# A change to a kernel

A Trainium2 kernel in raw Bass. Each change is traced through the code before it is run; then its result is given, and at the end why.

## The inputs

From the reference program:

~~~python
kernel_name = 'mk_flamingo_gated_d4_seqx_r4_ddd3a8'
~~~

The reference program's inputs, by name, type and shape:

~~~text
x: float32 [4, 512, 256]
ctx_512: float32 [4, 64, 128]
g_xattn: float32 [4]
g_ffn: float32 [4]
L0_xattn_Wk: float32 [256, 256]
L0_xattn_bk: float32 [256]
L0_xattn_Wq: float32 [256, 256]
L0_xattn_bq: float32 [256]
L0_xattn_Wv: float32 [256, 256]
L0_xattn_bv: float32 [256]
L0_xattn_Wck: float32 [128, 256]
L0_xattn_bck: float32 [256]
L0_xattn_Wcq: float32 [256, 256]
L0_xattn_bcq: float32 [256]
L0_xattn_Wcv: float32 [128, 256]
L0_xattn_bcv: float32 [256]
L0_xattn_Wp: float32 [256, 256]
L0_xattn_bp: float32 [256]
L0_ffn_W_fc: float32 [1024, 256]
L0_ffn_b_fc: float32 [1024]
L0_ffn_A_fc: float32 [16, 256]
L0_ffn_B_fc: float32 [1024, 16]
L0_ffn_W_proj: float32 [256, 1024]
L0_ffn_b_proj: float32 [256]
L0_ffn_A_proj: float32 [16, 1024]
L0_ffn_B_proj: float32 [256, 16]
L1_xattn_Wq: float32 [256, 256]
L1_xattn_Wkv: float32 [512, 128]
L1_xattn_Wo: float32 [256, 256]
L1_ffn_W_in: float32 [256, 1024]
L1_ffn_b_in: float32 [1024]
L1_ffn_W_out: float32 [1024, 256]
L1_ffn_b_out: float32 [256]
L2_xattn_Wq: float32 [256, 256]
L2_xattn_bq: float32 [256]
L2_xattn_Wk: float32 [128, 256]
L2_xattn_bk: float32 [256]
L2_xattn_Wv: float32 [128, 256]
L2_xattn_bv: float32 [256]
L2_ffn_w_g: float32 [256, 8]
L2_ffn_c_fc: float32 [8, 256, 1024]
L2_ffn_c_proj: float32 [8, 1024, 256]
L3_xattn_ln1_g: float32 [256]
L3_xattn_ln1_b: float32 [256]
L3_xattn_ln2_g: float32 [256]
L3_xattn_ln2_b: float32 [256]
L3_xattn_a1_wq: float32 [16, 256, 32]
L3_xattn_a1_wk: float32 [16, 256, 32]
L3_xattn_a1_wv: float32 [16, 256, 32]
L3_xattn_a1_li1_w: float32 [512, 256]
L3_xattn_a1_li1_b: float32 [256]
L3_xattn_a1_lnx_g: float32 [256]
L3_xattn_a1_lnx_b: float32 [256]
L3_xattn_a1_lny_g: float32 [256]
L3_xattn_a1_lny_b: float32 [256]
L3_xattn_a1_ln3_g: float32 [256]
L3_xattn_a1_ln3_b: float32 [256]
L3_xattn_a1_li2_w: float32 [256, 1024]
L3_xattn_a1_li2_b: float32 [1024]
L3_xattn_a1_li3_w: float32 [1024, 256]
L3_xattn_a1_li3_b: float32 [256]
L3_xattn_a2_wq: float32 [16, 256, 32]
L3_xattn_a2_wk: float32 [16, 128, 32]
L3_xattn_a2_wv: float32 [16, 128, 32]
L3_xattn_a2_li1_w: float32 [512, 256]
L3_xattn_a2_li1_b: float32 [256]
L3_xattn_a2_lnx_g: float32 [256]
L3_xattn_a2_lnx_b: float32 [256]
L3_xattn_a2_lny_g: float32 [128]
L3_xattn_a2_lny_b: float32 [128]
L3_xattn_a2_ln3_g: float32 [256]
L3_xattn_a2_ln3_b: float32 [256]
L3_xattn_a2_li2_w: float32 [256, 1024]
L3_xattn_a2_li2_b: float32 [1024]
L3_xattn_a2_li3_w: float32 [1024, 256]
L3_xattn_a2_li3_b: float32 [256]
L3_ffn_gate_w: float32 [16, 256]
L3_ffn_gate_bias: float32 [16]
L3_ffn_gate_proj: float32 [16, 352, 256]
L3_ffn_up_proj: float32 [16, 352, 256]
L3_ffn_down_proj: float32 [16, 256, 352]
L3_ffn_shared_gate_w: float32 [704, 256]
L3_ffn_shared_up_w: float32 [704, 256]
L3_ffn_shared_down_w: float32 [256, 704]
~~~

## The kernel

This version passes the check below. Parts that the changes do not touch are left out, as marked.

~~~python
import concourse.bass as bass
from concourse import mybir
from contextlib import ExitStack
F32 = mybir.dt.float32
U32 = mybir.dt.uint32
BF16 = mybir.dt.bfloat16
ALU = mybir.AluOpType
ACT = mybir.ActivationFunctionType
AX, AXY = mybir.AxisListType.X, mybir.AxisListType.XY
RMAX = bass.bass_isa.ReduceOp.max
P = 128
B, T, C = 4, 512, 256
QT = T // P
NT = B * QT
KC = C // P
TC, CC = 64, 128
H = 16
FF = 4 * C
FC = FF // P
D0, D3 = 16, 32
SLOT = 32
G = H * SLOT // P
# ... lines 23 to 25 left out
E3, I3 = 16, 352
NX3 = E3 + 2
IC3 = [128, 128, 96]
EPS = 1e-5
# ... lines 30 to 37 stand in the diff
    "w2a": dict(wq=2 * 256, wk=256, wv=256, bq=2, bk=2, wg=2 * E2),
    "w3a": dict(wq=2 * 512, wk=2 * 512, wv=2 * 512, li1=4 * 256, li2=2 * FF, li3=FC * 256,
                xg=2, xb=2, yg=2, yb=2, g3=2, b3=2, bh=FC),
    "w3b": dict(wq=2 * 512, wk=512, wv=512, li1=4 * 256, li2=2 * FF, li3=FC * 256,
                xg=2, xb=2, yg=1, yb=1, g3=2, b3=2, bh=FC),
    "w3g": dict(gw=2 * E3),
}
ROWS = ["b0v", "b0cv", "b0p", "b0proj", "b1out", "b2v", "ln1g", "ln1b", "ln2g", "ln2b",
# ... lines 46 to 54 left out
def width(pack):
    return sum(PACKS[pack].values())
def program(nc, x_in, ctxT_in, ctx_in, gates_in, packs_in, lora_in, rows_in, e2_in, e3_in,
            slots2, yslots2, slots3, yslots3, out):
    ctx = ExitStack()
    with ctx:
        def sems(stage, names):
# ... lines 62 to 68 stand in the diff
                   ("xn", QT * C), ("xT", KC * T), ("yT", KC * T), ("Pr", 2 * 1024), ("PT", 2 * 1024),
                   ("kv", 10368), ("wa", width("w0a") + width("w0f") + width("w1a")), ("wf", 2 * 2048 + FC)]
        for name, n in regions:
            LAY[name] = (at, n)
            at += n
        arena = ctx.enter_context(nc.sbuf_tensor("arena", [P, at], F32))
        slot_of3 = ctx.enter_context(nc.sbuf_tensor("slot_of3", [P, TOPK3 * NT], U32))
        weight_row3 = ctx.enter_context(nc.sbuf_tensor("weight_row3", [P, NB3], U32))
        batch_row3 = ctx.enter_context(nc.sbuf_tensor("batch_row3", [P, 3], U32))
        batch_u = ctx.enter_context(nc.sbuf_tensor("batch_u", [P, NB3], U32))
        lane_u = ctx.enter_context(nc.sbuf_tensor("lane_u", [P, 1], U32))
        row_of2 = ctx.enter_context(nc.sbuf_tensor("row_of2", [P, 2 * NT], U32))
        spare_u = ctx.enter_context(nc.sbuf_tensor("spare_u", [P, 2 * NT], U32))
        slot_of2 = ctx.enter_context(nc.sbuf_tensor("slot_of2", [P, 2 * NT], U32))
        ident16 = ctx.enter_context(nc.sbuf_tensor("ident16", [P, P], BF16))
        causal16 = ctx.enter_context(nc.sbuf_tensor("causal16", [P, P], BF16))
        zeros = ctx.enter_context(nc.sbuf_tensor("zeros", [P, C], F32))
        def region(name, off=0, n=None):
            a, size = LAY[name]
            n = size - off if n is None else n
            assert off + n <= at - a
            return arena[:, a + off:a + off + n]
        def view(name, pattern, start=0, cols=None, **k):
            return region(name, start, cols).rearrange(pattern, **k)
        PS = ctx.enter_context(nc.psum_tensor("PS", [P, 8, 512], F32))
# ... lines 94 to 96 left out
        ident = region("ident")
        ones = region("ones")
# ... lines 99 to 101 left out
        xT = view("xT", "p (k n) -> p k n", k=KC)
# ... lines 103 to 105 left out
        qT = view("qT", "p (k n) -> p k n", n=T)
        kT = view("kT", "p (k n) -> p k n", n=T)
# ... lines 108 to 111 left out
        row = {n: region("rows", i * C, C) for i, n in enumerate(ROWS)}
# ... lines 113 to 130 left out
        def kv_views(name, off, d):
            nch = H * d // P
# ... lines 133 to 145 left out
        def scratch(n):
            so[0] += n
            assert so[0] <= LAY["small"][1], so[0]
            return small[:, so[0] - n:so[0]]
        stats = scratch(QT * 6)
        mv = scratch(QT * 2)
        rstd = scratch(QT)
        varp = scratch(QT)
        nmax = scratch(64)
        rsum = scratch(64)
        rrec = scratch(64)
# ... lines 157 to 163 stand in the diff
        aw = scratch(3 * 16)
# ... lines 165 to 171 stand in the diff
        J_D, J_E, J_F, J_G, J_H = 12, 16, 20, 24, 40
        class Chain:
            def __init__(self, eng, sem, base=0, it=None, per=0):
                self.eng, self.sem, self.base, self.it, self.per, self.n = eng, sem, base, it, per, 0
# ... lines 176 to 183 left out
            def link(self, ins):
                self.wait(self.mark(ins))
            def close(self):
                assert self.it is None or self.n == self.per, f"{self.sem}: {self.n} steps, {self.per} said"
            def after(self, iterations=1):
                return self.base + self.n * iterations
        def dve_stats(src, tiles):
            nc.vector.memset(carrier, 0.0)
            for t in tiles:
                last = nc.vector.bn_stats(stats[:, 6 * t:6 * t + 6], src(t))
            return last
        def dve_norm(ch, it, src, dst, n=QT, first=0):
# ... lines 196 to 198 left out
            for t in range(n):
                last = v.bn_aggr(mv[:, 2 * t:2 * t + 2], stats[:, 6 * t:6 * t + 6])
# ... lines 201 to 203 left out
            for t in range(n):
                last = v.tensor_scalar(dst(t), src(t), mv[:, 2 * t:2 * t + 1], rstd[:, t:t + 1],
# ... lines 206 to 210 left out
        def pe_to_features(src, nchunk, bank0):
            last = []
# ... lines 213 to 224 left out
        def pe_context(pe, s, kv, wk, wv, kT_src, vdup, ready):
# ... lines 226 to 229 left out
            for b in range(B):
                nc.tensor.matmul(PS[:, 4 + b, 0:H * kv["d"]], vdup(b), wv, start=True, stop=True).then_inc(s["kv_psum"], 1)
        def dve_context(v, s, kv, inmask, bk, bv, tmp, ch):
            hc = P // kv["d"]
            for c in range(kv["nch"]):
# ... lines 235 to 240 left out
                for b in range(B):
                    nc.vector.tensor_tensor(
                        kv["k"][:, c, b, :].rearrange("p (h n) -> p h n", h=hc),
                        src[:, b * TC:(b + 1) * TC].unsqueeze(1).to_broadcast([P, hc, TC]),
                        inmask.unsqueeze(2).to_broadcast([P, hc, TC]), ALU.mult).then_inc(s["kv_ready"], 1)
            for b in range(B):
                v.wait_ge(s["kv_psum"], kv["nch"] + b + 1)
# ... lines 248 to 254 left out
                for j in range(2):
                    nc.vector.tensor_scalar(
                        vb[:, :, j, 0:kv["d"]],
                        src.rearrange("p (r j e) -> p r j e", j=2, e=kv["d"])[:, :, j, :],
                        half[:, j:j + 1], None, ALU.mult).then_inc(s["kv_ready"], 1)
# ... lines 260 to 262 left out
        half = region("in64")
# ... lines 264 to 268 left out
        def widths(t, causal):
            return (list(range(t + 1)), (t + 1) * P) if causal else (list(range(t, QT)), T)
        def span(kt, causal):
            return (kt * P, T) if causal else (0, (kt + 1) * P)
        def turned(kt, causal):
            lo, hi = span(kt, causal)
            n = (hi - lo) // P
            return BYLEN[n].rearrange("p (h q) -> p h q", h=4)
        def per_chunk(cfg):
# ... lines 278 to 286 stand in the diff
        def ring_of(cfg):
            ring, at_step = [], []
            for g, t in STEPS:
                mine = []
                for i, kt in enumerate(widths(t, cfg["causal"])[0]):
                    masked = not cfg["causal"] and kt == t
                    mine.append((len(ring), "d" if masked or i % 2 == 0 else "a", kt))
# ... lines 294 to 301 left out
        def upto(e, ring, r):
# ... lines 303 to 320 left out
        def pe_self(pe, s, it, j, cfg):
# ... lines 322 to 333 left out
                        ins = nc.tensor.matmul(PS[:, 6 + i % 2, 0:nv], cfg["xkv"][:, k, c * P:(c + 1) * P],
                                               cfg["wv"][:, k * nv:(k + 1) * nv], start=k == 0, stop=k == KC - 1)
# ... lines 336 to 343 left out
            def free_bank(r):
                if r >= 3:
                    if ring[r - 3] == "a":
                        pe.wait_ge(s["pT_act"], tally(cfg, it, "pT_act", upto("a", ring, r - 3)))
                    else:
                        pe.wait_ge(s["pT_dve"], tally(cfg, it, "pT_dve", upto("d", ring, r - 3)))
            for n in range(len(STEPS) + 1):
# ... lines 351 to 362 stand in the diff
                    if cfg["causal"]:
                        for hh in range(4):
                            nc.tensor.matmul(PS[:, hh, t * P:w], ident16[:, :], causal16[:, :], start=False, stop=True
                                             ).then_inc(s["scores"], 1)
                if n >= 1:
# ... lines 368 to 377 left out
                    if t == QT - 1:
                        last = mine[-1][0]
                        pe.wait_ge(s["pT_act"], tally(cfg, it, "pT_act", upto("a", ring, last)))
                        pe.wait_ge(s["pT_dve"], tally(cfg, it, "pT_dve", upto("d", ring, last)))
                        c, p = chunk_of(cfg, g)
                        if p == 0 and c >= 1:
                            pe.wait_ge(s["raw"], tally(cfg, it, "raw", c))
                        order = range(QT) if cfg["causal"] else range(QT - 1, -1, -1)
# ... lines 386 to 392 stand in the diff
                        ins.then_inc(s["av"], 1)
                        r, c = out_
                        free_bank(r)
                        pe.wait_ge(s["rrec"], tally(cfg, it, "rrec", c + 1))
                        for t in range(QT):
                            ins = nc.tensor.transpose(PS[:, 4 + r % 3, t * P:(t + 1) * P],
                                                      cfg["shares"][:, t * P:(t + 1) * P], ident)
                        ins.then_inc(s["pT_psum"], 1)
        def turn_copy(cfg, r, kt, t):
            lo, _ = span(kt, cfg["causal"])
            return (turned(kt, cfg["causal"])[:, :, t * P - lo:(t + 1) * P - lo],
                    PS[:, 4 + r % 3, :].rearrange("p (h q) -> p h q", h=4))
        def act_self(act, s, it, j, cfg):
# ... lines 406 to 413 left out
            def exp(n, hh):
                g, t = STEPS[n]
                w = widths(t, cfg["causal"])[1]
                m = n * 4 + hh
# ... lines 418 to 424 stand in the diff
                t = STEPS[n][1]
                mine = [x for x in at_step[n][0] if x[1] == "a"]
                for r, _, kt in mine[first:first + count]:
                    act.wait_ge(s["pT_psum"], tally(cfg, it, "pT_psum", r + 1))
                    to, of = turn_copy(cfg, r, kt, t)
                    nc.scalar.activation(to, of, ACT.Copy).then_inc(s["pT_act"], 1)
            for n in range(len(STEPS) + 1):
                for half in range(2):
# ... lines 433 to 437 left out
                if n >= 1 and at_step[n - 1][1] is not None:
                    c = at_step[n - 1][1][1]
                    act.wait_ge(s["av"], tally(cfg, it, "av", c + 1))
                    nc.scalar.activation(qT[:, c, :], PS[:, 7, :], ACT.Copy).then_inc(s["raw"], 1)
        def dve_self(v, s, it, j, cfg):
# ... lines 443 to 456 left out
            def turn(n, first, count):
                t = STEPS[n][1]
                mine = [x for x in at_step[n][0] if x[1] == "d"]
                for r, _, kt in mine[first:first + count]:
                    v.wait_ge(s["pT_psum"], tally(cfg, it, "pT_psum", r + 1))
                    to, of = turn_copy(cfg, r, kt, t)
                    if not cfg["causal"] and kt == t:
                        ins = nc.vector.tensor_tensor(to, of, region("later").unsqueeze(1).to_broadcast([P, 4, P]),
                                                      ALU.mult)
# ... lines 466 to 494 left out
        def pe_cross(pe, s, it, j, b, cfg):
# ... lines 496 to 498 left out
            for c in range(kv["nch"]):
                if c >= 2:
                    pe.wait_ge(s["q"], it * 4 + (c - 1) * (4 // kv["nch"]))
                for k in range(KC):
                    ins = nc.tensor.matmul(PS[:, 6 + c % 2, :], cfg["wq"][:, k * H * kv["d"] + c * P:k * H * kv["d"] + (c + 1) * P],
                                           xT[:, k, :], start=k == 0, stop=k == KC - 1)
                ins.then_inc(s["q_psum"], 4 // kv["nch"])
            pe.wait_ge(s["q"], it * 4 + 4)
            def scores(t):
                if t >= 2:
                    pe.wait_ge(s["shifted"], it * QT + t - 1)
                per = (P // kv["d"]) * TC
                for c in range(kv["nch"]):
                    bank, col = divmod(c * per, 512)
# ... lines 513 to 519 left out
            for t in range(QT):
# ... lines 521 to 533 left out
                for r in range(H // 2):
                    col = (r % 4) * 2 * (kv["d"] + 1)
# ... lines 536 to 540 left out
        def act_cross(act, s, it, j, b, cfg):
# ... lines 542 to 544 left out
            def exp(t):
                act.wait_ge(s["shifted"], it * QT + t + 1)
# ... lines 547 to 556 left out
        def dve_cross(v, s, it, j, b, cfg, ch):
# ... lines 558 to 561 left out
            for c in range(kv["nch"]):
                v.wait_ge(s["q_psum"], it * 4 + (c + 1) * (4 // kv["nch"]))
                if cfg["bq"] is not None:
                    nc.vector.tensor_scalar(cfg["q"][:, c, :], PS[:, 6 + c % 2, :], cfg["bq"][:, c:c + 1], cfg["scale"],
                                            ALU.add, ALU.mult).then_inc(s["q"], 4 // kv["nch"])
                else:
                    nc.vector.tensor_scalar(cfg["q"][:, c, :], PS[:, 6 + c % 2, :], cfg["scale"], None, ALU.mult
                                            ).then_inc(s["q"], 4 // kv["nch"])
            def shift(t):
# ... lines 571 to 576 left out
                nc.vector.tensor_tensor(
                    region("Pr", (t % 2) * 1024, 1024).rearrange("p (a h n) -> p a h n", a=2, n=TC), sc,
                    mx.rearrange("p (a h) -> p a h", a=2).unsqueeze(3).to_broadcast([P, 2, H // 2, TC]), ALU.subtract
                    ).then_inc(s["shifted"], 1)
# ... lines 581 to 593 left out
        def pe_turn_y(pe, s, it, cfg, y_wait):
            nch = cfg["nch"]
            y_wait()
            for c in range(nch):
                if c >= 2:
                    pe.wait_ge(s[("yT_even", "yT_odd")[c % 2]], it * 2 + (c // 2) * (4 // nch))
# ... lines 600 to 602 left out
                ins.then_inc(s["yT_psum"], 4 // nch)
            pe.wait_ge(s["yT_even"], it * 2 + 2)
            pe.wait_ge(s["yT_odd"], it * 2 + 2)
        def pe_out(s, cfg):
            nch = cfg["nch"]
# ... lines 608 to 613 left out
        def act_yT(act, s, it, cfg):
            for c in range(0, cfg["nch"], 2):
                act.wait_ge(s["yT_psum"], it * 4 + (c + 1) * (4 // cfg["nch"]))
                nc.scalar.activation(qT[:, c, :], PS[:, 6, :], ACT.Copy).then_inc(s["yT_even"], 4 // cfg["nch"])
        def dve_yT(v, s, it, cfg):
            for c in range(1, cfg["nch"], 2):
                v.wait_ge(s["yT_psum"], it * 4 + (c + 1) * (4 // cfg["nch"]))
                nc.vector.tensor_copy(qT[:, c, :], PS[:, 7, :]).then_inc(s["yT_odd"], 4 // cfg["nch"])
# ... lines 622 to 626 left out
        def dve_residual(v, s, it, b, bank0, gate, bias, ch, src=None):
# ... lines 628 to 657 left out
        def act_ffn(act, s, it, j, cfg):
            act.wait_ge(xf["xT_psum"], XT(j))
            cfg["copy_x_act"]()
            for f in range(FC):
                act.wait_ge(s["h_psum"], it * FC + f + 1)
                nc.scalar.activation(hT[:, f, :], PS[:, f % 4, :], ACT.Gelu, bias=cfg["b1"][:, f:f + 1]).then_inc(s["h"], 1)
# ... lines 664 to 684 left out
        def plain_copy_act():
            nc.scalar.activation(xT[:, 0, :], PS[:, 6, :], ACT.Copy).then_inc(xf["xT_act"], 1)
        def plain_copy_dve():
            nc.vector.tensor_copy(xT[:, 1, :], PS[:, 7, :]).then_inc(xf["xT_dve"], 1)
        def XT(j):
            return j * KC + KC
        def scaled_copies(g, bb, g2=None, b2=None):
            def a():
                ins = nc.scalar.activation(xT[:, 0, :], PS[:, 6, :], ACT.Identity, bias=bb[:, 0:1], scale=g[:, 0:1])
                if g2 is not None:
                    ins = nc.scalar.activation(xT2[:, 0, :], PS[:, 6, :], ACT.Identity, bias=b2[:, 0:1],
                                               scale=g2[:, 0:1])
                ins.then_inc(xf["xT_act"], 1)
            def d():
                ins = nc.vector.tensor_scalar(xT[:, 1, :], PS[:, 7, :], g[:, 1:2], bb[:, 1:2], ALU.mult, ALU.add)
                if g2 is not None:
                    ins = nc.vector.tensor_scalar(xT2[:, 1, :], PS[:, 7, :], g2[:, 1:2], b2[:, 1:2],
                                                  ALU.mult, ALU.add)
# ... lines 703 to 736 stand in the diff
        c0o = dict(nch=2, y=y0, wo=w0["wp"])
        c0f = dict(w1=w0f["wfc"], w2=w0f["wproj"], b1=w0f["bfc"],
                  copy_x_act=plain_copy_act, copy_x_dve=plain_copy_dve)
        c1c = dict(kv=kv1, norm=True, wq=w1["wq"], bq=None, scale=D0 ** -0.5, y=y0, q=qT,
                  copy_x_act=plain_copy_act, copy_x_dve=plain_copy_dve)
        c1o = dict(nch=2, y=y0, wo=w1["wo"])
        s0k, s1k = sems("kv0", "kv_psum kv_ready"), sems("kv1", "kv_psum kv_ready")
        ss, sc_, so_, sf = (sems("self", SELF_SEMS), sems("cross", CROSS_SEMS), sems("outproj", OUT_SEMS),
                            sems("ffn", FFN_SEMS))
        sq = sems("quant", "lora_psum folded amax all w1scale w1")
        gate_ready = sems("gate", "ready")["ready"]
        dve_step = sems("dve", "step")["step"]
        done = sems("done", "stages")["stages"]
        STAGE = {n: i + 1 for i, n in enumerate("l01 l1ffn l2a route2 l2moe l3a route3".split())}
        sd = sems("l1ffn", "win_psum win_act win_dve amax amax_all scale xq_act xq h_psum h hq_act hq out_psum "
# ... lines 752 to 758 left out
        def pe_l1ffn(pe):
# ... lines 760 to 771 left out
            with pe.Fori(0, B) as b:
                pe.wait_ge(s["xq"], b + 1)
# ... lines 774 to 834 left out
        def dve_l1ffn(v, base):
            s = sd
            v.memset(scratch(1), 0.0).then_inc(s["h"], 4)
# ... lines 838 to 852 left out
            with v.Fori(0, B) as b:
# ... lines 854 to 857 left out
                nc.vector.tensor_scalar(x, x, -32768.0, ax[:, 10:11], ALU.max, ALU.mult).then_inc(s["xq"], 1)
# ... lines 859 to 889 left out
            v.memset(scratch(1), 0.0).then_inc(done, 1)
            return ch.after()
        s2 = sems("l2a", "kv_psum kv q_psum q vb scores shifted probs pT_psum pT heads")
# ... lines 893 to 896 left out
        p2, pT2 = region("Pr", 0, QT * TC), region("PT", 0, QT * TC)
        def pe_l2a(pe):
            s = s2
            pe.wait_ge(ld["w2a"], 16)
            pe.wait_ge(done, STAGE["l1ffn"])
            for c in range(KC):
                nc.tensor.matmul(PS[:, c, 0:B * TC], w2["wk"][:, c * P:(c + 1) * P], ctxT, start=True, stop=True
                                 ).then_inc(s["kv_psum"], 1)
            for b in range(B):
                nc.tensor.matmul(PS[:, 4 + b, 0:C], ctxdup[:, b].rearrange("p j n -> p (j n)"), w2["wv"],
                                 start=True, stop=True).then_inc(s["kv_psum"], 1)
# ... lines 908 to 912 left out
                        ins = nc.tensor.matmul(PS[:, 6 + c, :], w2["wq"][:, k * C + c * P:k * C + (c + 1) * P],
                                               xT[:, k, :], start=k == 0, stop=k == KC - 1)
# ... lines 915 to 932 left out
        def act_l2a(act):
            s = s2
            with act.Fori(0, B) as b:
                act.wait_ge(xf["xT_psum"], XT(b + J_E))
                plain_copy_act()
                act.wait_ge(s["shifted"], b + 1)
                nc.scalar.activation(p2, p2, ACT.Exp).then_inc(s["probs"], 1)
                act.wait_ge(s["pT_psum"], b + 1)
                nc.scalar.activation(pT2, PS[:, 1, 0:2 * P], ACT.Copy).then_inc(s["pT"], 1)
        def dve_l2a(v, base):
# ... lines 943 to 945 left out
                nc.vector.tensor_scalar(k2T[:, c, :], PS[:, c, 0:B * TC], w2["bk"][:, c:c + 1], None, ALU.add
                                        ).then_inc(s["kv"], 1)
# ... lines 948 to 955 left out
            def batch_row(b, ch, last=False):
# ... lines 957 to 961 left out
                    nc.vector.tensor_scalar(qT[:, c, :], PS[:, 6 + c, :], w2["bq"][:, c:c + 1], None, ALU.add
                                            ).then_inc(s["q"], 1)
# ... lines 964 to 966 left out
                nc.vector.tensor_tensor(p2.rearrange("p (t n) -> p t n", t=QT), sc,
                                        nmax[:, 0:QT].unsqueeze(2).to_broadcast([P, QT, TC]), ALU.subtract
                                        ).then_inc(s["shifted"], 1)
# ... lines 970 to 988 left out
            v.memset(scratch(1), 0.0).then_inc(done, 1)
# ... lines 990 to 1056 left out
        def dve_rank(ch, val, rank, e, n=NT):
# ... lines 1058 to 1077 left out
        def dve_route2(v, base):
# ... lines 1079 to 1085 left out
            masks = temp(2 * NT * E2)
# ... lines 1087 to 1108 left out
            step, cur = 1, 0
            while step < nseg:
# ... lines 1111 to 1113 left out
                step, cur = 2 * step, 1 - cur
# ... lines 1115 to 1121 left out
            spare = temp(nseg)
# ... lines 1123 to 1134 left out
            V.tensor_copy(slot_of2[:, :], slot).then_inc(s["slots"], 1)
            ch.link(V.tensor_scalar(spare, slot, float(S2), None, ALU.min))
            V.tensor_copy(row_of2[:, :], spare).then_inc(s["slots"], 1)
# ... lines 1138 to 1144 left out
        def dve_route3(v, base):
# ... lines 1146 to 1178 left out
            wk = wcomb[:, 0:TOPK3 * NT].rearrange("p (k t) -> p k t", k=TOPK3)
# ... lines 1180 to 1190 left out
            step, cur = 1, 0
            while step < NT:
# ... lines 1193 to 1195 left out
                step, cur = 2 * step, 1 - cur
# ... lines 1197 to 1200 left out
            slots = ST3 * P
# ... lines 1202 to 1207 left out
            step, cur = 1, 0
            while step < E3:
# ... lines 1210 to 1212 left out
                step, cur = 2 * step, 1 - cur
# ... lines 1214 to 1221 left out
            V.tensor_copy(slot_of3[:, :], slot).then_inc(s["slots"], 1)
# ... lines 1223 to 1231 left out
            V.tensor_copy(weight_row3[:, :], row_).then_inc(s["slots"], 1)
# ... lines 1233 to 1271 left out
        def sp_moe2(sp):
# ... lines 1273 to 1278 left out
            def rows(e):
# ... lines 1280 to 1383 left out
        def pool_scatter2(pool):
# ... lines 1385 to 1388 left out
            for k in range(2):
                for t in range(NT):
                    at_ = bass.IndirectOffsetOnAxis(ap=slot_of2[:, k * NT + t:k * NT + t + 1], axis=0)
                    nc.gpsimd.indirect_dma_start(out=slots2, out_offset=at_, in_=XN[:, t, :], in_offset=None
                                                 ).then_inc(s["scattered"], 16)
        def pool_moe2(pool):
# ... lines 1395 to 1403 left out
            for q in range(2):
                for k in range(2):
                    for t in range(q * NT // 2, (q + 1) * NT // 2):
                        at_ = bass.IndirectOffsetOnAxis(ap=row_of2[:, k * NT + t:k * NT + t + 1], axis=0)
# ... lines 1408 to 1467 left out
        def sp_moe3(sp):
            s = s3m
            def rows(j, i):
# ... lines 1471 to 1478 left out
        def pe_moe3(pe):
# ... lines 1480 to 1488 left out
            def batch(jj, i, last=False):
                j = jj * 3 + i
                pe.wait_ge(s[f"w{i}"], jj * 16 + 16)
                pe.wait_ge(s["xT"], j + 1)
# ... lines 1493 to 1526 left out
        def dve_moe3(v):
            s = s3m
            def rows_copy(j, i):
                v.wait_ge(s["xT_psum"], j + 1)
                nc.vector.tensor_copy(xsT3[i].rearrange("p k n -> p (k n)"), PS[:, 6, :]).then_inc(s["xT"], 1)
# ... lines 1532 to 1565 left out
        carrier3 = scratch(1)
        def pool_moe3(pool):
            s = s3m
            def weights(j, i):
# ... lines 1570 to 1572 left out
                at_ = bass.IndirectOffsetOnAxis(ap=batch_row3[:, i:i + 1], axis=0)
                nc.gpsimd.indirect_dma_start(out=wbuf3[i], out_offset=None, in_=e3_in.rearrange("e p n -> (e p) n"),
                                             in_offset=at_).then_inc(s[f"w{i}"], 16)
# ... lines 1576 to 1579 left out
            pool.wait_ge(s["slots"], 2)
            for i in range(3):
                weights(i, i)
            pool.wait_ge(ld["zeroed"], 48)
            pool.wait_ge(xf["xn_ready"], J_H + B)
            for k in range(TOPK3):
                for t in range(NT):
                    at_ = bass.IndirectOffsetOnAxis(ap=slot_of3[:, k * NT + t:k * NT + t + 1], axis=0)
# ... lines 1588 to 1597 left out
            for q in range(B):
                for k in range(TOPK3):
                    for t in range(q * QT, (q + 1) * QT):
                        at_ = bass.IndirectOffsetOnAxis(ap=slot_of3[:, k * NT + t:k * NT + t + 1], axis=0)
                        nc.gpsimd.indirect_dma_start(out=yk3[:, k, t, :], out_offset=None, in_=yslots3, in_offset=at_
                                                     ).then_inc(s[f"gathered{q}"], 16)
        s3k = sems("kv3", "tok xT_psum xT kv_psum kv_ready")
        ca, cd = scaled_copies(w3["xg"], w3["xb"], w3["yg"], w3["yb"])
        c3s = dict(after=c0s, nq=4, nch=4, d=D3, causal=False, wq=w3["wq"], wk=w3["wk"], wv=w3["wv"], xq=xT, xkv=xT2,
                   evac=dict(q="d", k="a", v="d"), dve_q=q3_on_dve, act_k=k3_on_act, dve_v=v3_on_dve,
                   values=value3, shares=region("xT", 0, T), copy_x_act=ca, copy_x_dve=cd)
# ... lines 1609 to 1619 left out
        def pe_context3(pe):
            pe.wait_ge(ld["w3b"], 16)
# ... lines 1622 to 1625 left out
            pe_context(pe, s3k, kv3, w3b["wk"], w3b["wv"], ctx3.rearrange("p (b j n) -> p b j n", b=B, j=2)[:, :, 0, :],
                       lambda b: ctx3[:, b * P:(b + 1) * P], lambda: pe.wait_ge(s3k["xT"], 1))
            pe.wait_ge(s3k["kv_ready"], kv_count(kv3))
        def dve_context3(v, base):
            ch = Chain(v, dve_step, base)
            v.wait_ge(ld["ctx3"], 16)
            dve_norm(ch, N_CTX, lambda t: ctok[:, t, :], lambda t: xn[:, t, 0:CC]).then_inc(s3k["tok"], 1)
            v.wait_ge(s3k["xT_psum"], 1)
            v.wait_ge(ld["w3b"], 16)
            nc.vector.tensor_scalar(ctx3, PS[:, 0, :], w3b["yg"][:, 0:1], w3b["yb"][:, 0:1], ALU.mult, ALU.add
                                    ).then_inc(s3k["xT"], 1)
# ... lines 1637 to 1652 left out
        def dve_l3a(v, base):
            of = lambda z: (lambda t: z[:, t, :])
            def first_norms(b, ch):
# ... lines 1656 to 1659 left out
                dve_norm(ch, nb + 1, of(x1), of(xn)).then_inc(xf["xn_ready"], 1)
            def batch_row(b, ch, last=False):
# ... lines 1662 to 1664 left out
                dve_norm(ch, nb + 2, of(xo), of(xn), first=2).then_inc(xf["xn_ready"], 1)
# ... lines 1666 to 1669 left out
                dve_norm(ch, nb + 4, of(x1), of(xn)).then_inc(xf["xn_ready"], 1)
# ... lines 1671 to 1673 left out
                dve_norm(ch, nb + 5, of(xo), of(xn), first=2).then_inc(xf["xn_ready"], 1)
# ... lines 1675 to 1692 left out
            v.memset(scratch(1), 0.0).then_inc(done, 1)
# ... lines 1694 to 1697 left out
        def _(sp):
            sp.dma_start(X, x_in.rearrange("(t p) c -> p t c", p=P)).then_inc(ld["x"], 16)
            sp.dma_start(region("ctx"), ctxT_in).then_inc(ld["ctx"], 16)
            sp.dma_start(region("rows"), rows_in.rearrange("a n -> (a n)").partition_broadcast(P)).then_inc(ld["small"], 16)
            sp.dma_start(region("gates"), gates_in.rearrange("a n -> (a n)").partition_broadcast(P)).then_inc(ld["small"], 16)
            sp.dma_start(lora, lora_in).then_inc(ld["small"], 16)
            n = width("w0a")
            sp.dma_start(region("wa", 0, n), packs_in["w0a"]).then_inc(ld["w0a"], 16)
            sp.dma_start(region("wa", n + width("w0f"), width("w1a")), packs_in["w1a"]).then_inc(ld["w1a"], 16)
            sp.dma_start(region("wa", n, width("w0f")), packs_in["w0f"]).then_inc(ld["w0f"], 16)
            sp.dma_start(region("wf", 0, width("w1f")), packs_in["w1f"]).then_inc(ld["w1f"], 16)
            sp.wait_ge(cst["ready"], 1)
            sp.dma_start(slots2[0:S2, :].rearrange("(t p) c -> p t c", p=P),
                         zeros[:, :].unsqueeze(1).to_broadcast([P, S2 // P, C])).then_inc(ld["zeroed"], 16)
            sp.dma_start(yslots2[S2:S2 + P, :], zeros[:, :]).then_inc(ld["zeroed"], 16)
            sp.dma_start(slots3.rearrange("(t p) c -> p t c", p=P),
                         zeros[:, :].unsqueeze(1).to_broadcast([P, NB3 * ST3, C])).then_inc(ld["zeroed"], 16)
            sp.wait_ge(done, STAGE["l1ffn"])
            sp.dma_start(region("kv", 0, width("w2a")), packs_in["w2a"]).then_inc(ld["w2a"], 16)
            off = W3_OFF
            for name in ("w3a", "w3b", "w3g"):
                sp.dma_start(region("kv", off, width(name)), packs_in[name]).then_inc(ld[name], 16)
# ... lines 1720 to 1722 left out
            sp.dma_start(ctok, ctx_in.rearrange("p (b c) -> p b c", b=B)).then_inc(ld["ctx3"], 16)
# ... lines 1724 to 1726 left out
            for q in range(B):
                sp.wait_ge(s3m["acc"], 4 + 2 * NT + (q + 1) * TOPK3)
                sp.dma_start(out[q * T:(q + 1) * T, :].rearrange("(t p) c -> p t c", p=P), X[:, q * QT:(q + 1) * QT, :]
                             ).then_inc(ld["stored"], 16)
            sp.wait_ge(ld["stored"], B * 16)
        @block.gpsimd
        def _(pool):
            g = nc.gpsimd
            n = [0]
            def link(ins):
                n[0] += 1
                ins.then_inc(cst["step"], 1)
                pool.wait_ge(cst["step"], n[0])
            def select(out, pattern, op, fill, base, mult):
                return g.affine_select(out=out, in_=out, compare_op=op, fill=fill, base=base, pattern=pattern,
                                       channel_multiplier=mult)
            g.memset(ident, 0.0)
# ... lines 1744 to 1749 stand in the diff
            g.iota(lane_u[:, :], pattern=[[0, 1]], base=0, channel_multiplier=1)
            g.iota(spare_u[:, :], pattern=[[P, 2 * NT]], base=S2, channel_multiplier=1)
            for name in ("ones", "later", "upto", "in16", "in32", "in64", "lower"):
                last = g.memset(region(name), 1.0)
            link(last)
            link(select(ident, [[-1, P]], ALU.not_equal, 1.0, 0, 1))
            link(select(region("causal"), [[-1, P]], ALU.is_ge, NEG, 0, 1))
            link(select(region("later"), [[-1, P]], ALU.is_gt, 0.0, 0, 1))
            link(select(region("upto"), [[1, P]], ALU.is_ge, 0.0, 0, -1))
            for name, w in (("in16", 16), ("in32", 32), ("in64", 64)):
                link(select(region(name), [[-w, P // w]], ALU.is_ge, 0.0, 0, 1))
# ... lines 1761 to 1768 stand in the diff
            def quantise_w1():
                pool.wait_ge(sq["w1scale"], 1)
                for i, w in enumerate((w1f["winT"], w1f["wout"])):
                    w = w.rearrange("p (f c) -> p f c", f=FC)
                    inv, sc = (aw[:, o + 8 * i:o + 8 * i + 8].unsqueeze(2).to_broadcast([P, FC, C]) for o in (16, 32))
# ... lines 1774 to 1789 left out
                    pool_norm(pool, b * 6 + (N_G + i))
            pool_logits(pool, logits3())
            pool_moe3(pool)
        @block.tensor
# ... lines 1794 to 1799 stand in the diff
            def w1_here():
                pe.wait_ge(ld["w1a"], 16)
                pe.wait_ge(s0k["kv_ready"], kv_count(kv0))
            pe_context(pe, s1k, kv1, w1["wk"], w1["wv"], ctxT, lambda b: ctxdup[:, b].rearrange("p j n -> p (j n)"), w1_here)
# ... lines 1804 to 1809 stand in the diff
                pe_cross(pe, sc_, b * 2, None, b, c0c)
                pe_turn_y(pe, so_, b * 2, c0o, lambda: pe.wait_ge(sc_["y"], b * 2 * QT + QT))
                pe_out(so_, c0o)
# ... lines 1813 to 1820 left out
            pe.wait_ge(s2m["masks"], 1)
            masks = temps[:, 2 * NT * E2:4 * NT * E2]
            nc.tensor.matmul(PS[:, 0, 0:2 * NT * E2], region("upto"), masks, start=True, stop=True)
# ... lines 1824 to 1828 left out
            pe.wait_ge(ld["w3a"], 16)
# ... lines 1830 to 1839 left out
            pe.wait_ge(ld["w3g"], 16)
            pe_logits(pe, logits3())
            pe.wait_ge(s3m["chosen"], 1)
            nc.tensor.matmul(PS[:, 0, 0:NT * E3], region("upto"), chosen3, start=True, stop=True)
# ... lines 1844 to 1850 left out
        def _(act):
            act.wait_ge(ld["small"], 48)
            nc.scalar.activation(tg, region("gates"), ACT.Tanh).then_inc(gate_ready, 1)
            act.wait_ge(ld["w0a"], 16)
            act.wait_ge(ld["w0f"], 16)
            act.wait_ge(cst["masks"], 1)
# ... lines 1857 to 1869 left out
            act.wait_ge(ld["w3a"], 16)
            act.wait_ge(ld["w3b"], 16)
# ... lines 1872 to 1885 left out
        def _(v):
            ch = Chain(v, dve_step)
            v.wait_ge(cst["ready"], 1)
            v.wait_ge(ld["small"], 48)
# ... lines 1890 to 1899 stand in the diff
            nc.vector.tensor_reduce(amax[:, 1:2], w0f["wproj"], AX, ALU.max, apply_absolute_value=True).then_inc(sq["amax"], 1)
            dve_context(v, s1k, kv1, region("in16"), None, None, region("y"), ch)
            v.wait_ge(sq["all"], 1)
# ... lines 1903 to 1912 left out
            v.wait_ge(ld["w1f"], 16)
# ... lines 1914 to 1921 left out
            v.wait_ge(ld["x"], 16)
# ... lines 1923 to 1949 left out
            v.memset(scratch(1), 0.0).then_inc(done, 1)
# ... lines 1951 to 1965 left out
def kernel(**inputs):
    import numpy as np
    import concourse.bacc as bacc
    from concourse.bass_utils import run_bass_kernel_spmd
    a = {k: np.asarray(v) for k, v in inputs.items()}
    def chunks(w):
        k, m = w.shape
# ... lines 1973 to 1978 stand in the diff
    f0 = {k[7:]: v for k, v in a.items() if k.startswith("L0_ffn_")}
    x1 = {k[9:]: v for k, v in a.items() if k.startswith("L1_xattn_")}
    f1 = {k[7:]: v for k, v in a.items() if k.startswith("L1_ffn_")}
    x2 = {k[9:]: v for k, v in a.items() if k.startswith("L2_xattn_")}
    f2 = {k[7:]: v for k, v in a.items() if k.startswith("L2_ffn_")}
# ... lines 1984 to 1991 stand in the diff
        "w1f": [chunks(f1["W_in"].T), chunks(f1["W_out"]), column(f1["b_in"])],
        "w2a": [chunks(x2["Wq"]), x2["Wk"], x2["Wv"], column(x2["bq"]), column(x2["bk"]), chunks(f2["w_g"])],
        "w3g": [chunks(f3["gate_w"].T)],
    }
    for name, n in (("w3a", "a1_"), ("w3b", "a2_")):
        w = {k[3:]: v for k, v in x3.items() if k.startswith(n)}
        packs[name] = [chunks(heads(w["wq"])), chunks(heads(w["wk"])), chunks(heads(w["wv"])), chunks(w["li1_w"]),
                       chunks(w["li2_w"]), chunks(w["li3_w"]), column(w["lnx_g"]), column(w["lnx_b"]),
                       column(w["lny_g"]), column(w["lny_b"]), column(w["ln3_g"]), column(w["ln3_b"]),
                       column(w["li2_b"])]
    rows = [x0["bv"], x0["bcv"], x0["bp"], f0["b_proj"], f1["b_out"], x2["bv"], x3["ln1_g"], x3["ln1_b"],
            x3["ln2_g"], x3["ln2_b"], x3["a1_li1_b"], x3["a1_li3_b"], x3["a2_li1_b"], x3["a2_li3_b"], f3["gate_bias"]]
    ctx = a["ctx_512"]
# ... lines 2005 to 2027 left out
    scratch = [nc.dram_tensor(name, (n, C), F32, kind="Internal").ap()
# ... lines 2029 to 2035 left out
~~~

## The check

Each version is built for the chip and then run in the instruction-level simulator with its race detector on. The run must end, and the outputs must be finite and agree with the reference within bounds. A version can fail by a data race, a semaphore race, a deadlock, NaN or inf, wrong values, a read of memory that it has not written, or a refusal by the build. The simulator fills memory that was never written with NaN and refuses most reads of bytes that still belong to an earlier tile.

## Change 1, to the kernel above

~~~diff
--- before.py
+++ after.py
@@ -30,8 +30,8 @@
 ROUND = 12582912.0
 NEG = -1e30
 PACKS = {
-    "w0a": dict(wq=2 * 256, wk=2 * 256, wv=2 * 256, wcq=2 * 256, wck=256, wcv=256, wp=2 * 256,
-                bq=2, bk=2, bcq=2, bck=2),
+    "w0a": dict(wq=2 * 512, wk=2 * 512, wv=2 * 256, wcq=2 * 256, wck=256, wcv=256, wp=2 * 256,
+                bq=4, bk=4, bcq=2, bck=2),
     "w0f": dict(wfc=2 * FF, wproj=FC * 256, bfc=FC),
     "w1a": dict(wq=2 * 256, wk=256, wv=256, wo=2 * 256),
     "w1f": dict(winT=FC * 256, wout=FC * 256, bin=FC),
@@ -62,7 +62,7 @@
             return dict(**{n: ctx.enter_context(nc.semaphore(f"{stage}_{n}")) for n in names.split()})
         LAY, at = {}, 0
         regions = [("X", NT * C), ("rows", NROWS),
-                   ("ident", P), ("ones", P), ("causal", P), ("later", P), ("upto", P), ("ctx", 3 * B * TC),
+                   ("ident", P), ("ones", P), ("causal", P), ("later", P), ("upto", P), ("shift", P), ("ctx", 3 * B * TC),
                    ("in16", 8), ("in32", 4), ("in64", 2), ("lower", E3 * E3), ("gates", 8),
                    ("tgate", 8), ("small", 860),
                    ("qT", 4 * T), ("kT", 4 * T), ("V", QT * 512), ("y", QT * 512), ("spare", 1024),
@@ -157,7 +157,8 @@
         amax = scratch(16)
         mhalf = scratch(4)
         em = scratch(2)
-        bqm = scratch(4)
+        bqm = scratch(8)
+        bk0 = scratch(2)
         carrier = scratch(1)
         cround = scratch(1)
         wcomb = scratch(NT * NX3)
@@ -165,7 +166,7 @@
         ax = scratch(16)
         mv3 = mv.rearrange("p (t k) -> p t k", k=2)
         ld = sems("ld", "zeroed x ctx small w0a w0f w1a w1f w2a w3a w3b w3g stored ctx3")
-        cst = sems("const", "step ready masks")
+        cst = sems("const", "step ready masks shifted packed")
         norm = sems("norm", "var rstd")
         xf = sems("features", "xn_ready xT_psum xT_act xT_dve")
         N_L01, N_D, N_E, N_F, N_CTX, N_G, N_H = 0, 12, 16, 20, 24, 25, 49
@@ -278,9 +279,17 @@
             return SLOT // cfg["d"]
         def chunk_of(cfg, g):
             return g // per_chunk(cfg), g % per_chunk(cfg)
-        def sum_col(cfg, g, t, hh):
-            c, p = chunk_of(cfg, g)
-            return ((c * QT + t) * 4 + hh) * per_chunk(cfg) + p
+        def head_of(cfg, g, hh):
+            c, turn = chunk_of(cfg, g)
+            if per_chunk(cfg) == 1:
+                return c, c, 4 * c + hh
+            half = (hh % 2) ^ turn
+            return 2 * c + half, c, 8 * c + 4 * half + hh
+        def strip_of(cfg, h):
+            return h * cfg["d"] % P // SLOT * SLOT
+        def sum_col(cfg, t, h):
+            c, rest = divmod(h, P // cfg["d"])
+            return (c * QT + t) * (P // cfg["d"]) + rest
         def sums_of(cfg, c):
             n = QT * 4 * per_chunk(cfg)
             return slice(c * n, (c + 1) * n)
@@ -351,12 +360,12 @@
                 if n < len(STEPS):
                     g, t = STEPS[n]
                     kts, w = widths(t, cfg["causal"])
-                    kc = chunk_of(cfg, g)[0]
                     for hh in range(4):
                         if n >= 1:
                             pe.wait_ge(s["probs"], tally(cfg, it, "probs", (n - 1) * 4 + hh + 1))
-                        rows = slice(32 * hh, 32 * hh + 32)
-                        ins = nc.tensor.matmul(PS[:, hh, 0:w], qT[rows, g, t * P:(t + 1) * P], kT[rows, kc, 0:w],
+                        rows = slice(SLOT * hh, SLOT * hh + SLOT)
+                        qc, kc, _ = head_of(cfg, g, hh)
+                        ins = nc.tensor.matmul(PS[:, hh, 0:w], qT[rows, qc, t * P:(t + 1) * P], kT[rows, kc, 0:w],
                                                start=True, stop=not cfg["causal"])
                         if not cfg["causal"]:
                             ins.then_inc(s["scores"], 1)
@@ -386,7 +395,9 @@
                         for i, kt in enumerate(order):
                             lo, hi = span(kt, cfg["causal"])
                             for hh in range(4):
-                                ins = nc.tensor.matmul(PS[32 * hh:32 * hh + 32, 7, lo:hi], cfg["values"](kt, g, hh),
+                                h = head_of(cfg, g, hh)[2]
+                                at_ = strip_of(cfg, h)
+                                ins = nc.tensor.matmul(PS[at_:at_ + SLOT, 7, lo:hi], cfg["values"](kt, h),
                                                        turned(kt, cfg["causal"])[:, hh, :], start=p == 0 and i == 0,
                                                        stop=p == per_chunk(cfg) - 1 and i == QT - 1)
                     if out_ is not None:
@@ -418,7 +429,7 @@
                 act.wait_ge(s["nmax"], tally(cfg, it, "nmax", m + 1))
                 if m >= 6:
                     act.wait_ge(s["pT_psum"], tally(cfg, it, "pT_psum", at_step[(m - 6) // 4][0][-1][0] + 1))
-                col = sum_col(cfg, g, t, hh)
+                col = sum_col(cfg, t, head_of(cfg, g, hh)[2])
                 nc.scalar.activation(PRB[m % 6][:, 0:w], PS[:, hh, 0:w], ACT.Exp, bias=nmax[:, m:m + 1],
                                      accum_out=rsum[:, col:col + 1]).then_inc(s["probs"], 1)
             def turn(n, first, count):
@@ -703,34 +714,45 @@
                 ins.then_inc(xf["xT_dve"], 1)
             return a, d
         w0, w0f, w1, w3, w3b = W["w0a"], W["w0f"], W["w1a"], W["w3a"], W["w3b"]
-        V0 = region("V", 0, QT * H * SLOT).rearrange("p (t c p2 h e) -> p t c p2 h e", t=QT, c=2, p2=2, h=4)
+        V0 = region("V", 0, QT * H * SLOT).rearrange("p (t h x e) -> p t h x e", t=QT, h=H // 2, x=2)
         y0 = region("y", 0, QT * H * D0).rearrange("p (t c) -> p t c", t=QT)
         V3 = region("V", 0, QT * H * D3).rearrange("p (t c) -> p t c", t=QT)
         y3 = region("y", 0, QT * H * D3).rearrange("p (t c) -> p t c", t=QT)
+        wq0, wk0 = region("spare", T, 2 * C), w0["wq"][:, 0:2 * C]
+        b0qk = region("wa", width("w0a") - 12, 8)
+        def pe_shift():
+            nc.tensor.matmul(PS[:, 3, 0:8], region("shift"), b0qk, start=True, stop=True).then_inc(cst["shifted"], 1)
+        def dve_biases(v, ch):
+            v.wait_ge(cst["shifted"], 1)
+            ch.link(nc.vector.tensor_copy(bqm[:, 4:8], PS[:, 3, 1:8:2]))
+            nc.vector.tensor_scalar(bqm[:, 0:4:2], w0["bq"][:, 0:4:2], D0 ** -0.5, None, ALU.mult)
+            nc.vector.tensor_scalar(bqm[:, 1:4:2], bqm[:, 4:6], D0 ** -0.5, None, ALU.mult)
+            nc.vector.tensor_tensor(bk0, w0["bk"][:, 0:4:2], bqm[:, 6:8], ALU.add).then_inc(cst["masks"], 1)
         def q0_on_act(c, bank):
             for p in range(2):
                 ins = nc.scalar.activation(qT[:, 2 * c + p, :], PS[:, bank, :], ACT.Identity,
                                            bias=bqm[:, 2 * c + p:2 * c + p + 1], scale=em[:, p:p + 1])
             return ins
         def k0_on_dve(c, bank):
-            return nc.vector.tensor_scalar(kT[:, c, :], PS[:, bank, :], w0["bk"][:, c:c + 1], None, ALU.add)
+            return nc.vector.tensor_scalar(kT[:, c, :], PS[:, bank, :], bk0[:, c:c + 1], None, ALU.add)
         def v0_on_dve(t, bank):
-            of = PS[:, bank, 0:C].rearrange("p (c h p2 e) -> p c p2 h e", c=2, h=4, p2=2)
-            bias = row["b0v"].rearrange("p (c h p2 e) -> p c p2 h e", c=2, h=4, p2=2)
-            for p in range(2):
-                ins = nc.vector.tensor_tensor(V0[:, t, :, p, :, p * D0:(p + 1) * D0], of[:, :, p], bias[:, :, p], ALU.add)
+            of = PS[:, bank, 0:C].rearrange("p (h x e) -> p h x e", x=2, e=D0)
+            bias = row["b0v"].rearrange("p (h x e) -> p h x e", x=2, e=D0)
+            for x in range(2):
+                ins = nc.vector.tensor_tensor(V0[:, t, :, x, x * D0:(x + 1) * D0], of[:, :, x, :], bias[:, :, x, :],
+                                              ALU.add)
             return ins
-        def value0(kt, g, hh):
-            return V0[:, kt, g // 2, g % 2, hh, :]
+        def value0(kt, h):
+            return V0[:, kt, h // 2, h % 2, :]
         def q3_on_dve(c, bank):
             return nc.vector.tensor_scalar(qT[:, c, :], PS[:, bank, :], D3 ** -0.5, None, ALU.mult)
         def k3_on_act(c, bank):
             return nc.scalar.activation(kT[:, c, :], PS[:, bank, :], ACT.Copy)
         def v3_on_dve(t, bank):
             return nc.vector.tensor_copy(V3[:, t, :], PS[:, bank, :])
-        def value3(kt, g, hh):
-            return V3[:, kt, (g * 4 + hh) * D3:(g * 4 + hh + 1) * D3]
-        c0s = dict(after=None, nq=2, nch=2, d=D0, causal=True, wq=w0["wq"], wk=w0["wk"], wv=w0["wv"], xq=xT, xkv=xT,
+        def value3(kt, h):
+            return V3[:, kt, h * D3:(h + 1) * D3]
+        c0s = dict(after=None, nq=2, nch=2, d=D0, causal=True, wq=wq0, wk=wk0, wv=w0["wv"], xq=xT, xkv=xT,
                    evac=dict(q="a", k="d", v="d"), act_q=q0_on_act, dve_k=k0_on_dve,
                    dve_v=v0_on_dve, values=value0, shares=region("spare", 0, T), copy_x_act=plain_copy_act, copy_x_dve=plain_copy_dve)
         c0c = dict(kv=kv0, norm=False, wq=w0["wcq"], bq=w0["bcq"], scale=D0 ** -0.5, y=y0, q=kT)
@@ -1744,6 +1766,7 @@
             g.memset(region("causal"), 0.0)
             g.memset(mhalf, -0.5)
             g.memset(zeros[:, :], 0.0)
+            g.memset(region("shift"), 0.0)
             g.memset(cround, ROUND)
             g.memset(region("V"), 0.0)
             g.iota(batch_u[:, :], pattern=[[1, NB3]], base=0, channel_multiplier=0)
@@ -1761,8 +1784,17 @@
                 link(select(region(name), [[w, P // w]], ALU.is_ge, 0.0, w - 1, -1))
             g.tensor_copy(ident16[:, :], ident)
             g.tensor_copy(causal16[:, :], region("causal"))
+            link(select(region("shift"), [[1, P]], ALU.not_equal, 1.0, -D0, -1))
             select(view("lower", "p (i j) -> p i j", i=E3), [[1, E3], [-1, E3]], ALU.is_gt, 0.0, 0, 0
                    ).then_inc(cst["ready"], 1)
+            pool.wait_ge(ld["w0a"], 16)
+            for to, of in ((wq0, w0["wq"]), (wk0, w0["wk"])):
+                to = to.rearrange("p (k h x e) -> p k h x e", k=4, h=4, x=2)
+                of = of.rearrange("p (k x h s) -> p k x h s", k=4, x=2, h=4)
+                for x in range(2):
+                    last = g.tensor_copy(to[:, :, :, x, :], of[:, :, x, :, 0:D0])
+                link(last)
+            g.memset(carrier3, 0.0).then_inc(cst["packed"], 1)
             pool.wait_ge(sq["amax"], 1)
             link(g.partition_all_reduce(amax[:, 2:4], amax[:, 0:2], P, RMAX))
             g.tensor_copy(amax[:, 6:8], amax[:, 2:4]).then_inc(sq["all"], 1)
@@ -1794,6 +1826,8 @@
         def _(pe):
             pe.wait_ge(ld["ctx"], 16)
             pe.wait_ge(cst["ready"], 1)
+            pe.wait_ge(ld["w0a"], 16)
+            pe_shift()
             def w0_here():
                 pe.wait_ge(ld["w0a"], 16)
             pe_context(pe, s0k, kv0, w0["wck"], w0["wcv"], ctxT, lambda b: ctxdup[:, b].rearrange("p j n -> p (j n)"), w0_here)
@@ -1804,6 +1838,7 @@
             pe.wait_ge(s1k["kv_ready"], kv_count(kv1))
             pe.wait_ge(ld["small"], 48)
             pe_lora()
+            pe.wait_ge(cst["packed"], 1)
             with pe.Fori(0, B) as b:
                 pe_self(pe, ss, b, b * 3, c0s)
                 pe.wait_ge(ss["pT_dve"], y_done(c0s, b, 1))
@@ -1890,10 +1925,7 @@
             v.wait_ge(ld["w0a"], 16)
             ch.link(nc.vector.tensor_reduce(em, region("in16").rearrange("p (a j) -> p j a", j=2), AX, ALU.add))
             ch.link(nc.vector.tensor_scalar(em, em, D0 ** -0.5, None, ALU.mult))
-            for c in range(2):
-                ins = nc.vector.tensor_tensor(bqm[:, 2 * c:2 * c + 2], em, w0["bq"][:, c:c + 1].to_broadcast([P, 2]),
-                                              ALU.mult)
-            ins.then_inc(cst["masks"], 1)
+            dve_biases(v, ch)
             dve_context(v, s0k, kv0, region("in16"), w0["bck"], row["b0cv"], region("y"), ch)
             v.wait_ge(ld["w0f"], 16)
             nc.vector.tensor_reduce(amax[:, 0:1], w0f["wfc"], AX, ALU.max, apply_absolute_value=True)
@@ -1973,6 +2005,10 @@
         return w.reshape(k // P, P, m).transpose(1, 0, 2).reshape(P, -1)
     def column(v):
         return v.reshape(-1, P).T
+    def slots(w):
+        z = np.zeros(w.shape[:-1] + (H, SLOT), w.dtype)
+        z[..., :D0] = w.reshape(w.shape[:-1] + (H, D0))
+        return z.reshape(w.shape[:-1] + (H * SLOT,))
     def heads(w):
         return w.transpose(1, 0, 2).reshape(w.shape[1], -1)
     x0 = {k[9:]: v for k, v in a.items() if k.startswith("L0_xattn_")}
@@ -1984,8 +2020,8 @@
     x3 = {k[9:]: v for k, v in a.items() if k.startswith("L3_xattn_")}
     f3 = {k[7:]: v for k, v in a.items() if k.startswith("L3_ffn_")}
     packs = {
-        "w0a": [chunks(x0["Wq"]), chunks(x0["Wk"]), chunks(x0["Wv"]), chunks(x0["Wcq"]), x0["Wck"],
-                x0["Wcv"], chunks(x0["Wp"]), column(x0["bq"]), column(x0["bk"]), column(x0["bcq"]),
+        "w0a": [chunks(slots(x0["Wq"])), chunks(slots(x0["Wk"])), chunks(x0["Wv"]), chunks(x0["Wcq"]), x0["Wck"],
+                x0["Wcv"], chunks(x0["Wp"]), column(slots(x0["bq"])), column(slots(x0["bk"])), column(x0["bcq"]),
                 column(x0["bck"])],
         "w0f": [chunks(f0["W_fc"].T), chunks(f0["W_proj"].T), column(f0["b_fc"])],
         "w1a": [chunks(x1["Wq"].T), x1["Wkv"].T[:, :C], x1["Wkv"].T[:, C:], chunks(x1["Wo"].T)],
~~~

### Trace

1. The diff in order.
- PACKS: `w0a` wq and wk become 1024 columns each, bq and bk 4. Region "shift" (128) is new.
- Scratch: `bqm` 8, `bk0` 2. Semaphores `shifted`, `packed` are new.
- `head_of`, `strip_of` and a new `sum_col` replace the old head mapping. Scores take `qc, kc`; AV goes to bank 7 at `strip_of`; exp takes the new column.
- `V0`, `value0`, `value3` are re-indexed. `wq0` is spare[512:1024]; `wk0` is the first 512 columns of `w0["wq"]`. `pe_shift` writes bank 3 columns 0..7; `dve_biases` reads them.
- Pool: shift memset and select, four packing copies, `packed`. PE gets new waits. DVE calls `dve_biases`. Host: `slots`.

2. Packing. `slots` puts head j at columns 32j..32j+15, 512 per contraction chunk. The source `p (k x h s)` with k=4, x=2, h=4 gives s=32, so k is (contraction chunk, c) and the head is 8c+4x+h. The destination `p (k h x e)` gives 4·4·2·16 = 512 columns, and head 8c+4x+h lands at row 32h+16x of output chunk c. Both APs have three free dims, and Pool touches SBUF only. Sizes match 2·C, with 256 columns per contraction chunk as nq=nch=2 needs.

3. Does packing wk destroy wq too early? wk is written into `w0["wq"][:, 0:512]`, which the first pair reads. `link(last)` sits inside the outer loop, so Pool waits for the second wq copy. Each core handles its own 16 partitions in order, and the copies cross no partitions, so the first wq copy's reads are over as well. The w0a DMA is covered by `pool.wait_ge(ld["w0a"], 16)`. The second pair is linked before `g.memset(carrier3, 0.0).then_inc(cst["packed"], 1)`, and PE waits for `packed` before the Fori. `carrier3` is assigned at program level above the blocks.

4. Biases. `column(slots(bq))` is [128,4]; column 2c+x holds head 8c+4x+i at row 32i+e, e<16. For x=1 the rows have to move up 16. The select with base -16, pattern +m, multiplier -k writes 1 where m=k+16, and matmul gives out[m] = b[m-16]. The other rows are zero, so nothing spills. `b0qk` starts at width-12: the tail is 4+4+2+2 = 12, hence bq then bk. `PS[:, 3, 1:8:2]` is bq1, bq3, bk1, bk3, landing in bqm[4:8]. Then bqm 0,2 take bq0,bq2 scaled, bqm 1,3 take the shifted pair scaled, and `bk0` is bk[0:4:2] plus bqm[6:8]. Right for c=0 and c=1.

5. Is the shift matrix complete when PE reads it? Its memset precedes a linked instruction, its select is itself linked, and only then does the `lower` select increment `ready`. PE waits for `ready` and for ld w0a. `shifted` rides on the matmul, and DVE waits for 1. The copy into bqm is linked before bqm[4:6] is read. `masks` is on the last of the DVE operations, a strict FIFO engine, so ACT's wait covers the two bqm writes before it. No cycle appears: PE needs only SP and Pool's constants before the shift; Pool's packing needs only w0a.

6. Bank 3 reuse. Context for d=16 has nch=2; the printed part uses 4+b, and the K-bank lines are left out. Later, PE waits `s0k["kv_ready"]` and `s1k["kv_ready"]` before `pe_lora` and the loop. DVE produces those after reading bank 3, so scores in bank 3 cannot collide with it.

7. Heads by hand, d=16, c=0. turn 0: hh 0..3 have half 0,1,0,1, heads 0,5,2,7, qc 0,1,0,1. turn 1: half 1,0,1,0, heads 4,1,6,3. All eight are covered. The q chunk 2c+half is masked by em to row group 16·half, and at rows 32hh holds head 8c+4half+hh; kT chunk c has both heads there and the zero rows of q remove the other. For c=1 add 8.

8. Do two heads of one turn share a strip, so that `start` clears a partial sum? Strips are 16h%128//32·32. Turn 0: heads 0,5,2,7 give 0,64,32,96. Turn 1: 4,1,6,3 give 64,0,96,32. Each strip gets one head per turn, and `start=p == 0 and i == 0` reaches each quadrant once, over lo:hi = 0:512 since kt=0 is first. The second turn adds heads 1,3,4,6. Even heads fill value columns 0..15 and odd ones 16..31, the rest zeroed by `g.memset(region("V"), 0.0)`. Strip rows come out in natural head order. The bits are per bank and quadrant, so the strips do not disturb one another.

9. V and sums. `V0` has 8·2·32 = 512 columns per t; head h is at h//2, h%2. PSUM and bias columns viewed as (h x e) are natural. `sum_col` is (c·4+t)·8+h%8; the old one was hh·2+p, also natural order, so `sums_of` ranges still hold. For d=32, `head_of` gives c, c, 4c+hh, strip 32hh, column (c·4+t)·4+hh: identical to before. `value3` follows.

10. qT reuse: raw for chunk 0 overwrites qT[:,0] after AV of g=1. Scores for g=2,3 use qc 2,3, so nothing alive is lost. For c=1, raw writes qT[:,1], which no remaining score reads.

11. Space: arena columns are X 4096, rows at most about 3840, constants 768, ctx 768, small tables 286, small 860, qT to spare 9216, xn to yT 3072, Pr/PT 4096, kv 10368, wa 4108+4104+1536 = 9748, wf 4104: 51222, or 204,888 bytes. The printed extra tensors add about 2.5 KB (NB3 unseen), near 207 KB against about 212,800. It fits, not by a wide margin. `small` grows by 6 of 860; some of its other users are left out.

12. Does anything else write spare[512:1024] during the four iterations? `shares` takes 0:512. The definition of xT2 and other possible users are left out; the printed lines show no other writer in this stage.

13. Forecast: the riskiest access is wk packed over wq's bytes, closed by `link(last)` and `pe.wait_ge(cst["packed"], 1)`. Strips, biases and columns all agree. What remains is the unseen use of spare and of small; a pass is expected.

Verdict before the run: it passes the check (chance of passing: 84 in 100).

### Result

The version passed the check. It also gave the right result on a Trainium2 chip.

## Why change 1 passed

A near version read memory that it had not written, or went out of bounds:

~~~text
RuntimeError: Attempt to read data for sbuf tensor arena (id: 6) accessed memory that's uninitialized
~~~

From that version to this one:

~~~diff
--- before.py
+++ after.py
@@ -720,5 +720,5 @@
         y3 = region("y", 0, QT * H * D3).rearrange("p (t c) -> p t c", t=QT)
         wq0, wk0 = region("spare", T, 2 * C), w0["wq"][:, 0:2 * C]
-        b0qk = region("wa", 2 * 512 + 2 * 512 + 4 * 512 + 2 * 256, 8)
+        b0qk = region("wa", width("w0a") - 12, 8)
         def pe_shift():
             nc.tensor.matmul(PS[:, 3, 0:8], region("shift"), b0qk, start=True, stop=True).then_inc(cst["shifted"], 1)
~~~

The easiest place to break was the address of the biases for the shift matmul. `b0qk = region("wa", width("w0a") - 12, 8)` keeps it right. By the new `PACKS` entry, w0a holds 1024+1024+512+512+256+256+512 = 4096 weight columns, then bq 4, bk 4, bcq 2, bck 2, 4108 in all. So 4108-12 = 4096, and the eight columns are bq and bk. PE waits `ld["w0a"]` at 16 before `pe_shift()`, so the w0a DMA has written them.

The near version's sum, `2 * 512 + 2 * 512 + 4 * 512 + 2 * 256`, is 4608. That lies past w0a's 4108 columns, at columns 500 to 507 of w0f, which sits next in `wa`. SP issues w0f after w0a and w1a, on its own semaphore, and no line before the matmul waits for `ld["w0f"]`. The message names an uninitialized read of `arena`; this matmul is likely the reader, since only that line differs. Even with w0f landed, these would be weights instead of biases (not run).

The deciding rule, from code and message: a read at a hand-counted offset in a loaded pack must stay inside the bytes whose load was awaited.

The trace in hindsight. Step 4 decided it: it recounted the tail, 4+4+2+2 = 12, and found bq then bk; step 5 added the w0a wait that covers the read. Recounted and confirmed: 51222 arena columns, 204,888 bytes, with rows taken at 3840 as in step 11 (NROWS is left out); heads 0,5,2,7 then 4,1,6,3; strips 0,64,32,96 then 64,0,96,32. Step 13 ranked the in-place wk packing as riskiest, while the near version failed at the bias address that step 4 had already closed. Steps 6, 11 and 12 rested partly on left-out lines (the K banks, NB3 and some of small's users, other users of spare); the pass on the simulator and the right result on the chip settle those doubts for this version.

To carry over. When a change widens fields of a packed weight buffer and reads some by offset, add up the pack's fields to check the offset, then check that the wait before the read is for the load that writes exactly those columns.
